# A change to a kernel

A Trainium2 kernel in raw Bass. Each change is traced through the code before it is run; then its result is given, and at the end why.

## The inputs

From the reference program:

~~~python
kernel_name = 'mk_seq_postln_d1_jaxref_r8_0fd8a5'
~~~

The reference program's inputs, by name, type and shape:

~~~text
L0_attn_x: float32 [32, 256, 128]
L0_attn_Ws: float32 [16, 128]
L0_attn_bs: float32 [16]
L0_attn_Wi: float32 [16, 128]
L0_attn_bi: float32 [16]
L0_attn_Wo: float32 [128, 16]
L0_attn_bo: float32 [128]
L0_attn_Wg: float32 [128, 128]
L0_attn_bg: float32 [128]
L0_attn_ln_w: float32 [128]
L0_attn_ln_b: float32 [128]
L0_attn_A: float32 [16, 16]
L0_ffn_gate_w: float32 [8, 128]
L0_ffn_gate_b: float32 [8]
L0_ffn_w1: float32 [8, 128, 176]
L0_ffn_b1: float32 [8, 176]
L0_ffn_w3: float32 [8, 128, 176]
L0_ffn_b3: float32 [8, 176]
L0_ffn_w2: float32 [8, 176, 128]
L0_ffn_b2: float32 [8, 128]
L0_ffn_sw1: float32 [128, 176]
L0_ffn_sb1: float32 [176]
L0_ffn_sw3: float32 [128, 176]
L0_ffn_sb3: float32 [176]
L0_ffn_sw2: float32 [176, 128]
L0_ffn_sb2: float32 [128]
~~~

## The kernel

This version passes the check below. Parts that the changes do not touch are left out, as marked.

~~~python
import concourse.bass as bass
from concourse import mybir
from contextlib import ExitStack
from functools import partial
def rnn_gate_moe_block(nc, x, Ws, bs, Wi, bi, Wo, bo, Wg, bg, ln_w, ln_b, A,
                       gate_w, gate_b, w1, b1, w3, b3, w2, b2, sw1, sb1, sw3, sb3, sw2, sb2, out):
    fp32, bf16, int32 = mybir.dt.float32, mybir.dt.bfloat16, mybir.dt.int32
    ALU, ACT, AX = mybir.AluOpType, mybir.ActivationFunctionType, mybir.AxisListType
    B, S, D = x.shape
    N = A.shape[0]
    E, _, H = w1.shape
    P = 128
    STEPS = 16
    TOK = B * STEPS
    Q = TOK // P
    TILES = S // STEPS
    REST = H - P
    EPS = 1e-5
    FILLER, TAKEN = -2e30, -1e30
    ROUNDER = float(3 * 2 ** 22)
    EARLY = 10
    PAGE, HALF = 2 * P, 2
    PAGES = [-((E * (PAGE - 1) - 2 * TOK * EARLY) // PAGE)]
    PAGES.append((2 * TOK * TILES + E * (PAGE - 1)) // PAGE - PAGES[0])
    PHASES = (EARLY - 1, TILES - 1)
    EARLY_PAGES = (2 * TOK * EARLY + E * (PAGE - 1)) // PAGE
    STRIDE = TOK * TILES + PAGE
    ROW = D + 2
    DEST, GAIN = D, D + 1
    SLOTS_OUT = 2 * TOK * TILES
    W1A, W3A, WB, W2A, W2B, WIDE = 0, P, 2 * P, 3 * P, 4 * P, 5 * P
    BIAS = WB + REST
    REST3 = 64
    NARROW = 66
    ONE, LARGE = 64, 64.0
    AT = dict(load=-56, in_stats=-44, in_rstd=-42, in_scale=-34, in_norm=-23, xnT=-18, xnT_out=-16, gate=-14, gate_out=-12, u=-4,
              ho=16, og=19, ogT=21, x1=23, mid_stats=25, mid_root0=26, mid_root1=27, mid_root2=28,
              mid_norm0=31, mid_norm1=33, second=34, x1T=36, x1T_out=38, logits=42, logits_out=43, shared=39)
    AT_OWN = {
        0: dict(AT, xnT=-19, xnT_out=-17, u=-10, gate=0, gate_out=2),
        1: dict(AT, in_norm=-17, xnT=-12, xnT_out=-11, u=-9, gate=-7, gate_out=-6),
        14: dict(AT, x1=23, mid_stats=24, mid_root0=25, mid_root1=25, mid_root2=26, mid_norm0=27, mid_norm1=28,
                 second=29, x1T=29, x1T_out=30, logits=33, logits_out=33),
        15: dict(AT, og=18, ogT=19, x1=20, mid_stats=20, mid_root0=21, mid_root1=21, mid_root2=22, mid_norm0=23,
                 mid_norm1=24, second=24, x1T=25, x1T_out=26, logits=28, logits_out=28)}
    GROUPS = [(0, 1), (2, 3), (4, 5), (6, 7), (8, 9), (10, 11), (12, 13), (14, 15)]
    ROUTE = dict(top=46, tanh=48, exp=49, score=51, best=53, take=55, choose=57, rank=61, place=63, weigh=66, count=65, table=67, ends=67, sums=72, passed=75, jumped=75, pages=78, rest=80, scatter=66)
    ROUTE_LATE = {
        9: dict(top=46, tanh=47, exp=48, score=50, best=52, take=54, choose=56, rank=61, place=63, weigh=65, count=65, table=67, ends=67, sums=72, passed=75, jumped=75, pages=78, rest=80, scatter=65),
        11: dict(top=46, tanh=48, exp=50, score=52, best=54, take=56, choose=59, rank=65, place=67, weigh=70, count=70, table=71, ends=71, sums=71, passed=71, jumped=71, pages=71, rest=73, scatter=71),
        13: dict(top=44, tanh=45, exp=46, score=46, best=47, take=47, choose=48, rank=49, place=50, weigh=50, count=50, table=50, ends=50, sums=50, passed=50, jumped=50, pages=50, rest=52, scatter=52),
        15: dict(top=28, tanh=28, exp=29, score=29, best=30, take=30, choose=31, rank=32, place=32, weigh=33, count=33, table=34, ends=35, sums=36, passed=37, jumped=38, pages=40, rest=40, scatter=34)}
    RATE = {9: 0.5, 11: 2, 13: 2, 15: 2}
    PAD_AT, PAGES_FROM = 277, 250
    LOOK = 4
    NX, NW, NH, NY, NT, NE, NL, NG, NS, NP, NB = 10, 7, 3, 5, 5, 8, 5, 3, 3, 3, 4
    APART, FILL, AFTER, BETWEEN = 0, 0, 6, 3
    STAGES = ("T", "xT", "w3a", "w1a", "wb", "t3a", "za", "t3b", "zb", "silu", "down", "down_too", "out", "send")
    SPARSE = dict(zip(STAGES, (0, 0, 1, 2, 4, 2, 4, 8, 9, 12, 15, 16, 20, 21)))
    HOLE = dict(zip(STAGES, (0, 0, 1, 1, 2, 2, 3, 3, 4, 5, 7, 7, 9, 10)))
    DENSE = dict(zip(STAGES, (0, 0, 1, 1, 1, 1, 1, 1, 1, 1, 3, 3, 3, 4)))
    def at(what, k):
        return STEPS * k + AT_OWN.get(k, AT)[what]
    def routed(what, b):
        k = GROUPS[b][-1]
        return STEPS * k + ROUTE_LATE.get(k, ROUTE)[what]
    def event(what, n, after=0):
        found = [k for k in range(TILES) if at(what, k) == n - after]
        return found[0] if found else None
    def group(what, n):
        found = [b for b in range(len(GROUPS)) if routed(what, b) == n]
        return found[0] if found else None
    def group_of(k):
        return next(b for b, tiles in enumerate(GROUPS) if k in tiles)
    def closes(b):
        return GROUPS[b][-1] in PHASES
    def phase_of(b):
        return PHASES.index(GROUPS[b][-1])
# ... lines 79 to 82 left out
        for i, unit in enumerate(kept[:FILL]):
# ... lines 84 to 92 left out
        for unit in among + behind:
# ... lines 94 to 96 left out
    UNITS = lay_out_units()
    UNIT_AT = {unit[0]: u for u, unit in enumerate(UNITS)}
    SHARED_UNIT = {unit[2:4]: u for u, unit in enumerate(UNITS) if unit[1] == "shared"}
    UNIT_OF_PAGE = {unit[2]: u for u, unit in enumerate(UNITS) if unit[1] == "page"}
    BASE_PAGE = [0, PAGES[0]]
    LATE = min(k for k in range(TILES) if at("x1T", k) >= STEPS * TILES)
    LATE_GROUP = min(b for b in range(len(GROUPS)) if routed("rank", b) > at("x1", LATE))
    HELD = [(at("x1T", k), at("x1T_out", k) + 1) for k in range(LATE)]
# ... lines 105 to 138 left out
                slot["out"] = max(slot["out"], slot["down_too"])
                slot["send"] = max(slot["send"], slot["out"] + 1)
                for what in STAGES:
                    slot[what] = max(slot[what], old[what])
            slots.append(slot)
            if kind == "page":
                pages.append(slot)
        return slots
    SLOT = lay_out_stages()
    def stage(what, n):
        return [u for u, slot in enumerate(SLOT) if slot[what] == n]
    def units_at(n, *whats):
        return [u for u, slot in enumerate(SLOT) if any(slot[what] == n for what in whats)]
    def pages_at(what, n):
        return [(u, UNITS[u][2]) for u in stage(what, n) if UNITS[u][1] == "page"]
    def page_start(j):
        return UNITS[UNIT_OF_PAGE[j]][0]
    LOAD_AT = []
    for j in range(sum(PAGES)):
        n = page_start(j) - LOOK
        if j >= NW:
            n = max(n, SLOT[UNIT_OF_PAGE[j - NW]]["down_too"])
        if j >= NX:
            n = max(n, SLOT[UNIT_OF_PAGE[j - NX]]["send"])
        LOAD_AT.append(max(n, LOAD_AT[-1]) if LOAD_AT else n)
    SOON, GAP = 6, 4
    STORED = [SLOT[UNIT_OF_PAGE[j - 1]]["send"] for j in (EARLY_PAGES, sum(PAGES))]
    SUM_AT = {k: STORED[0] + 4 + GAP * k if k < SOON else STORED[1] + 4 + 3 * (k - SOON) for k in range(TILES)}
    SUM_SOON = dict(load=-2, add=0, add_too=1, stats=2, stats_too=3, root0=4, root1=5, root2=6, scale=7, norm0=8, norm1=9, store=11)
    SUM_LAST = dict(load=-5, add=0, fold=1, add_too=2, stats=3, stats_too=3, rstd=4, scale=6, norm0=7, norm1=8, store=9)
    def summed(n, what):
        found = [k for k in range(TILES) if n == SUM_AT[k] + (SUM_SOON if k < SOON else SUM_LAST).get(what, END)]
        return found[0] if found else None
    BEGIN, END = -48, max(SUM_AT.values()) + 14
    def scatters(n):
        found = []
        for b, tiles in enumerate(GROUPS):
            first = routed("scatter", b)
            rate = RATE.get(tiles[-1], 0.5)
            if n >= first:
                found += [(b, i) for i in range(2 * Q * len(tiles)) if n == first + int(i / rate)]
        return found
    xv = x.rearrange("b (k tq q) d -> k b tq (q d)", tq=STEPS // Q, q=Q)
    ov = out.rearrange("b (k tq q) d -> k b tq (q d)", tq=STEPS // Q, q=Q)
    with ExitStack() as ctx:
        def sb(name, shape, dt=fp32):
            return ctx.enter_context(nc.sbuf_tensor(name, shape, dt))
        def pb(name, shape=(P, TOK)):
            return ctx.enter_context(nc.psum_tensor(name, list(shape), fp32))
        def sem(name):
            return ctx.enter_context(nc.semaphore(name))
        xs = nc.dram_tensor("xs", (E * STRIDE + PAGE, ROW), fp32).ap()
        ys = nc.dram_tensor("ys", (SLOTS_OUT + PAGE, D), fp32).ap()
        packed = nc.dram_tensor("packed", (E, P, WIDE), fp32).ap()
# ... lines 193 to 227 left out
        NORMS = {"in": 2, "mid": 2, "out": 3}
# ... lines 229 to 233 left out
        J = 2 * Q
# ... lines 235 to 242 left out
        srow, both = sb("srow", [P, J, E]), sb("both", [P, J])
# ... lines 244 to 258 left out
        t3a, t3b = [sb(f"t3a{i}", [P, PAGE]) for i in range(2)], [sb(f"t3b{i}", [REST, PAGE]) for i in range(2)]
        z, hid = [sb(f"z{i}", [P, 2 * PAGE]) for i in range(2)], [sb(f"hid{i}", [P, 2 * PAGE]) for i in range(NH)]
        yp = [sb(f"yp{i}", [P, HALF, D]) for i in range(NY)]
        yl = [weights[:, 0:E, :].rearrange("p e f -> p (e f)")[:, i * 2 * TOK:(i + 1) * 2 * TOK].rearrange(
            "p (q c d) -> p q c d", q=Q, c=2) for i in range(NL)]
        passed, jump = ([wp[i][0:1, 0:PAGES[0] * E].rearrange("p (j e) -> p j e", e=E),
                         weights[0:1, 2 * i:2 * i + 2, :].rearrange("p a f -> p (a f)")[:, 0:PAGES[1] * 2 * E].rearrange("p (j e) -> p j e", e=2 * E)]
                        for i in range(2))
        FOLD = 3
        ysum = [sb(f"ysum{i}", [P, Q - FOLD, D]) for i in range(2)]
        yo, yn = xt[0:4], [xt[4], xn, x1r[0]]
        pu = [pb(f"pu{i}") for i in range(2)]
        pm = pb("pm")
        pt, p1, p3, ph, py = pb("pt"), pb("p1"), pb("p3"), pb("ph"), pb("py")
        po = [pu[0], pu[1], pm, pt]
        def transposer(k):
            return pt if k < LATE else pu[k % 2]
        def ranker(b):
            return pt if b < LATE_GROUP else pu[LATE % 2]
        vectors_loaded, biases_loaded, rows_zeroed = sem("vectors_loaded"), sem("biases_loaded"), sem("rows_zeroed")
        state_weights_loaded, out_weights_loaded = sem("state_weights_loaded"), sem("out_weights_loaded")
        weights_zeroed, weights_loaded, gate_b_loaded = sem("weights_zeroed"), sem("weights_loaded"), sem("gate_b_loaded")
        biases_ready, packed_stored = sem("biases_ready"), sem("packed_stored")
        id_made, const_made, pool_step, consts_ready = sem("id_made"), sem("const_made"), sem("pool_step"), sem("consts_ready")
        setup_dve, setup_tr = sem("setup_dve"), sem("setup_tr")
        state_weights_ready, out_weights_ready = sem("state_weights_ready"), sem("out_weights_ready")
        x_loaded = [sem(f"x_loaded{i}") for i in range(NT)]
        bn_done = {w: sem(f"bn_done_{w}") for w in ("in", "mid", "out")}
        ve_ready = {w: sem(f"ve_ready_{w}") for w in ("in", "mid", "out")}
        mv_ready = {w: sem(f"mv_ready_{w}") for w in ("in", "mid", "out")}
        pool_r, root_step = {w: sem(f"pool_r_{w}") for w in ("in", "out")}, {w: sem(f"root_step_{w}") for w in ("mid", "out")}
# ... lines 290 to 293 left out
        v_ready, second_copied = sem("v_ready"), [sem(f"second_copied{i}") for i in range(NE)]
        half_kept = [sem(f"half_kept{i}") for i in range(NE)]
        x1T_ps, x1T_ready = sem("x1T_ps"), sem("x1T_ready")
        lg_ps, lg_ready, route_step, th_ready = sem("lg_ps"), sem("lg_ready"), sem("route_step"), sem("th_ready")
        held_ready, rank_ps, place_ready, gain_ready = sem("held_ready"), sem("rank_ps"), sem("place_ready"), sem("gain_ready")
        count_ps, table_step, table_ready = sem("count_ps"), sem("table_step"), sem("table_ready")
# ... lines 300 to 303 left out
        xpT_ps, xpT_ready, w3_ps = sem("xpT_ps"), sem("xpT_ready"), sem("w3_ps")
        t3a_ready, t3b_ready = sem("t3a_ready"), sem("t3b_ready")
        za_ready, zb_ready, hid_ready, down_ps = sem("za_ready"), sem("zb_ready"), sem("hid_ready"), sem("down_ps")
        w1_ps, wb_ps = sem("w1_ps"), sem("wb_ps")
        evacuated, y_scattered = sem("evacuated"), [sem(f"y_scattered{i}") for i in range(NY)]
        yl_loaded, ysum_ready, yo_ready = [sem(f"yl_loaded{i}") for i in range(NL)], sem("ysum_ready"), sem("yo_ready")
        po_ps = sem("po_ps")
        out_stored = [sem(f"out_stored{i}") for i in range(3)]
        consts_set = sem("consts_set")
        block = ctx.enter_context(nc.Block())
        def wait(eng, s, v):
            if v > 0:
                eng.wait_ge(s, v)
        def step_cols(t):
            tq, q = divmod(t, Q)
            return slice(q * P + tq, (q + 1) * P, STEPS // Q)
        def x1_rows(k, c):
            first = (k % NE) * 2 * Q + c * Q
            return x1[:, first:first + Q, 0:D]
        def summed_rows(i, q):
            return po[i % 4][:, q * D:(q + 1) * D] if q < FOLD and i >= SOON else yo[i % 4][:, q, :]
        def on_pool(w, turn):
            return turn - SOON if w == "out" else turn
        def of_sum(k):
            return slice(FOLD if k >= SOON else 0, Q)
        def kept_of(k):
            return len(range(k, APART - 1, -NE))
        def x1T_half(k, h):
            return x1T[h][k if h else k % NS][:, :]
        def scattered(b):
            return 16 * 2 * Q * len(GROUPS[b])
        TABLE, ROOT, THIRD = 23, 8, 0.375 ** 0.5
        b_of_phase = [group_of(k) for k in PHASES]
        IDLE = {-19: 12, -10: 4}
        GUESS = float(0x5f3759df)
        def page_done(j):
            return 32 * (j // NY + 1)
        @block.sync
        def _(sp):
            def one_row(v):
                return v.rearrange("(a d) -> a d", a=1)
            def load_x(k):
                if k >= NT:
                    sp.wait_ge(v_ready, k - NT + 1)
                sp.dma_start(xt[k % NT][:, :, :].rearrange("p q d -> p (q d)"), xv[k]).then_inc(x_loaded[k % NT], 16)
            load_x(0)
            for dst, src in ((ws_t, Ws), (wi_t, Wi), (a_t, A), (wg_t, Wg)):
                sp.dma_start(dst[:, :], src).then_inc(state_weights_loaded, 16)
            load_x(1)
            sp.wait_ge(rows_zeroed, 1)
            for dst, src in ((wo_t[:, :], Wo), (gw_t[:, :], gate_w), (woT[N:N + 1, :], one_row(bo))):
                sp.dma_start(dst, src).then_inc(out_weights_loaded, 16)
            load_x(2)
            for r, at, width, src, ssrc in ((0, 0, P, b1[:, 0:P], sb1[0:P]), (1, 0, P, b3[:, 0:P], sb3[0:P]),
                                            (2, 0, REST, b1[:, P:H], sb1[P:H]), (3, REST3, REST, b3[:, P:H], sb3[P:H])):
                sp.dma_start(brow[r * (E + 1):r * (E + 1) + E, at:at + width], src).then_inc(biases_loaded, 16)
                sp.dma_start(brow[r * (E + 1) + E:(r + 1) * (E + 1), at:at + width], one_row(ssrc)).then_inc(biases_loaded, 16)
            sp.dma_start(gb[:, :], gate_b.partition_broadcast(P)).then_inc(gate_b_loaded, 16)
# ... lines 362 to 373 left out
            def pad_behind(e):
                if e == 0:
                    sp.wait_ge(ends_ready, 1)
                end = sp.value_load(page_end[0:1, e:e + 1], min_val=e * STRIDE, max_val=e * STRIDE + TOK * TILES)
                sp.dma_start(xs[bass.ds(end, PAGE), :].rearrange("(p h) f -> p (h f)", h=HALF),
                             pad[:, :, :].rearrange("p h f -> p (h f)")).then_inc(pad_stored, 16)
            def load_page(j, c):
                i = j - BASE_PAGE[c]
                if i == 0:
                    sp.wait_ge(table_ready, c + 1)
                    if c == 1:
                        sp.wait_ge(pad_stored, 16 * (1 + E))
# ... lines 386 to 392 left out
                sp.dma_start(xp[j % NX][:, :, :].rearrange("p h f -> p (h f)"),
                             xs[bass.ds(first, PAGE), :].rearrange("(p h) f -> p (h f)", h=HALF)).then_inc(xp_loaded[j % NX], 16)
                expert = sp.value_load(page_expert[c][0:1, i:i + 1], min_val=0, max_val=E - 1)
                if j >= NW:
                    sp.wait_ge(down_ps, UNIT_OF_PAGE[j - NW] + 1)
                sp.dma_start(wp[j % NW][:, :], packed[bass.ds(expert, 1)].rearrange("a p f -> (a p) f")).then_inc(wp_loaded[j % NW], 16)
            loads = [(LOAD_AT[j], j, c) for c in range(2) for j in range(BASE_PAGE[c], BASE_PAGE[c] + PAGES[c])]
# ... lines 400 to 438 left out
        def _(g):
# ... lines 440 to 445 left out
            def constants():
# ... lines 447 to 449 left out
                g.memset(pad[:, :, GAIN:ROW], 0.0).then_inc(pad_made, 1)
                g.iota(pad[:, :, DEST].bitcast(int32), pattern=[[1, HALF]], base=SLOTS_OUT, channel_multiplier=HALF).then_inc(pad_made, 1)
                g.iota(region_i[:, :], pattern=[[STRIDE // P, E]], base=0, channel_multiplier=0)
                g.iota(at_i[:, :], pattern=[[PAGE, max(PAGES)]], base=0, channel_multiplier=0)
# ... lines 454 to 461 left out
            def rsqrt(w, turn):
                i = turn % NORMS[w]
                g.wait_ge(ve_ready[w], turn + 1)
                wait(g, normed[w], turn - NORMS[w] + 1)
                g.tensor_tensor(out=rstd[w][i][:, :], in0=ve[w][i][:, :], in1=neghalf[:, :], op=ALU.pow).then_inc(pool_r[w], 1)
            def scatter_in(b, i):
# ... lines 468 to 470 left out
                if i == 0:
                    g.wait_ge(gain_ready, b + 1)
                    g.wait_ge(dest_made, GROUPS[b][-1] + 1)
                    for tile in GROUPS[b]:
                        g.wait_ge(second_copied[tile % NE], 16 * (tile // NE + 1))
# ... lines 476 to 479 left out
            def scatter_out(j):
                g.wait_ge(evacuated, UNIT_OF_PAGE[j] + 1)
                for h in range(HALF):
                    g.indirect_dma_start(out=ys[:, :],
                                         out_offset=bass.IndirectOffsetOnAxis(ap=xp[j % NX][:, h, DEST:DEST + 1].bitcast(int32), axis=0),
                                         in_=yp[j % NY][:, h, :], in_offset=None,
                                         bounds_check=SLOTS_OUT - 1, oob_is_err=False).then_inc(y_scattered[j % NY], 16)
# ... lines 487 to 509 left out
        def _(act):
            act.wait_ge(rows_zeroed, 1)
            for r, src in enumerate((bg, ln_w, ln_b, bs, bi)):
                act.dma_start(vrow[r:r + 1, 0:src.shape[0]], src.rearrange("(a d) -> a d", a=1)).then_inc(vectors_loaded, 16)
            act.wait_ge(const_made, 1)
            nc.scalar.activation(primer[:, :], neghalf[:, :], ACT.Silu)
            def normalize(w, turn, src, dst, groups):
                i = turn % NORMS[w]
                act.wait_ge(shift_ready[w], turn + 1)
                for q in groups:
                    ins = nc.scalar.activation(dst[:, q, :], src(q), ACT.Identity, scale=rstd[w][i][:, q:q + 1],
                                               bias=shift[w][i][:, q:q + 1])
                if groups[-1] == Q - 1:
                    ins.then_inc(normed[w], 1)
            def bias_of(u, col, height, base=0):
                if UNITS[u][1] == "shared":
                    return weights[base:base + height, E, BIAS + col:BIAS + col + 1]
                return wp[UNITS[u][2] % NW][base:base + height, BIAS + col:BIAS + col + 1]
            def third_a(u):
                wait(act, za_ready, u - 1)
                act.wait_ge(w3_ps, u + 1)
                nc.scalar.activation(t3a[u % 2][:, :], p3[:, 0:PAGE], ACT.Identity, bias=bias_of(u, 1, P)).then_inc(t3a_ready, 1)
            def third_b(u):
                wait(act, zb_ready, u - 1)
                act.wait_ge(wb_ps, u + 1)
                nc.scalar.activation(t3b[u % 2][:, :], ph[REST3:REST3 + REST, 0:PAGE], ACT.Identity,
                                     bias=bias_of(u, 3, REST, REST3)).then_inc(t3b_ready, 1)
            def silu(u):
                wait(act, down_ps, u - NH + 1)
                act.wait_ge(za_ready, u + 1)
                act.wait_ge(zb_ready, u + 1)
                nc.scalar.activation(hid[u % NH][:, :], z[u % 2][:, :], ACT.Silu).then_inc(hid_ready, 1)
            for n in range(BEGIN, END):
                if n == at("xnT_out", 0):
                    act.wait_ge(state_weights_ready, 1)
                if 0 <= n < STEPS * TILES:
                    k, t = divmod(n, STEPS)
                    c = step_cols(t)
                    act.wait_ge(h_ps, n + 1)
                    nc.scalar.activation(hT[k % 2][0:N, c], pu[k % 2][0:N, c], ACT.Tanh, bias=bu[:, 0:1]).then_inc(h_ready, 1)
                for q in range(Q):
                    k = event("in_norm", n, q)
# ... lines 552 to 554 left out
                for h in range(2):
# ... lines 556 to 570 left out
                    if k is not None:
                        act.wait_ge(x1T_ps, k + 1)
                        if k >= NS and h == 0:
                            act.wait_ge(lg_ps, k - NS + 1)
                            act.wait_ge(wb_ps, SHARED_UNIT[k - NS, 0] + 1)
                        ins = nc.scalar.activation(x1T_half(k, h), transposer(k)[:, cols], ACT.Identity)
                        if h:
                            ins.then_inc(x1T_ready, 1)
                b = group("tanh", n)
                if b is not None:
# ... lines 581 to 583 left out
                for u, j in pages_at("xT", n):
                    act.wait_ge(xpT_ps, j + 1)
                    if j >= NP:
                        act.wait_ge(wb_ps, UNIT_OF_PAGE[j - NP] + 1)
                    nc.scalar.activation(xpT[j % NP][:, :], pt[:, 0:PAGE], ACT.Identity).then_inc(xpT_ready, 1)
                for u in units_at(n, "t3a", "t3b", "silu"):
                    if SLOT[u]["t3a"] == n:
# ... lines 591 to 604 left out
        def _(v):
            count_of = [0]
            def link(ins):
                count_of[0] += 1
                ins.then_inc(setup_dve, 1)
                v.wait_ge(setup_dve, count_of[0])
# ... lines 611 to 620 left out
            def sum_weights():
                v.wait_ge(state_weights_loaded, 16 * 4)
                link(tt(out=wsi_t[:, :], in0=ws_t[:, :], in1=wi_t[:, :], op=ALU.add))
            def state_weights():
                v.wait_ge(setup_tr, 1)
                t = p1
                link(nc.vector.tensor_copy(vcol[:, :], t[:, 320:352]))
                tt(out=bu[:, :], in0=bsc, in1=bic, op=ALU.add)
                nc.vector.tensor_scalar(out=bgh[:, :], in0=bgc, scalar1=0.5, scalar2=None, op0=ALU.mult)
                nc.vector.tensor_copy(wsiT[:, 0:N], t[:, 0:N])
                nc.vector.tensor_copy(wgT[:, :], t[:, 144:144 + D])
                nc.vector.tensor_copy(aT[0:N, 0:N], t[0:N, 272:272 + N]).then_inc(state_weights_ready, 1)
# ... lines 633 to 650 left out
            def expert_biases():
                v.wait_ge(weights_loaded, 16 * 14)
                v.wait_ge(setup_tr, 3)
                nc.vector.tensor_scalar(out=weights[ONE:ONE + 1, :, W2B:W2B + D], in0=weights[ONE:ONE + 1, :, W2B:W2B + D],
                                        scalar1=1.0 / LARGE, scalar2=None, op0=ALU.mult)
                nc.vector.tensor_copy(weights[:, :, BIAS:BIAS + 4],
                                      ph[:, 0:4 * (E + 1)].rearrange("p (r e) -> p e r", r=4)).then_inc(biases_ready, 1)
# ... lines 658 to 677 left out
            def scale(w, turn):
                i = turn % NORMS[w]
                if on_pool(w, turn) < 0:
                    v.wait_ge(root_step[w], ROOT * (turn + 1))
                else:
                    v.wait_ge(pool_r[w], on_pool(w, turn) + 1)
                wait(v, normed[w], turn - NORMS[w] + 1)
                nc.vector.scalar_tensor_tensor(out=shift[w][i][:, :], in0=mv[w][i][:, :, 0], scalar=-1.0,
                                               in1=rstd[w][i][:, :], op0=ALU.mult, op1=ALU.mult).then_inc(shift_ready[w], 1)
# ... lines 687 to 689 left out
                def then(step):
                    v.wait_ge(root_step[w], ROOT * k + step)
# ... lines 692 to 713 left out
            def columns(b):
                return Q * len(GROUPS[b])
            def across(t):
                return t.unsqueeze(2).to_broadcast([P, t.shape[1], E])
            def chained(b, step):
                if step:
                    v.wait_ge(route_step, 22 * b + step)
            def route_top(b):
                j = columns(b)
                v.wait_ge(lg_ready, GROUPS[b][-1] + 1)
                nc.vector.tensor_reduce(out=row["max"][:, 0:j], in_=lg[b % 2][:, 0:j, :], op=ALU.max, axis=AX.X).then_inc(route_step, 1)
                chained(b, 1)
                tt(out=ex8["ls"][:, 0:j, :], in0=lg[b % 2][:, 0:j, :], in1=across(row["max"][:, 0:j]), op=ALU.subtract).then_inc(route_step, 1)
# ... lines 727 to 743 left out
                nc.vector.tensor_reduce(out=row["sum"][:, 0:j], in_=ex8["ex"][:, 0:j, :], op=ALU.add, axis=AX.X).then_inc(route_step, 1)
# ... lines 745 to 753 left out
            def route_best(b):
                j = columns(b)
                chained(b, 11)
                for i in range(j):
                    ins = nc.vector.max(out=top[:, i, :], in_=bz[:, i, 0:E])
                ins.then_inc(route_step, 1)
                chained(b, 12)
                nc.vector.tensor_copy(best[:, 0:j, 0:2], top[:, 0:j, 0:2]).then_inc(route_step, 1)
            def route_take(b):
                j = columns(b)
                chained(b, 13)
                for i in range(j):
                    ins = nc.vector.match_replace(out=taken[:, i, :], in_to_replace=best[:, i, :], in_values=bz[:, i, :], imm_value=TAKEN)
                ins.then_inc(route_step, 1)
# ... lines 768 to 799 left out
                def twice(t):
                    return t.unsqueeze(1).to_broadcast([P, 2, j, E])
# ... lines 802 to 811 left out
            def tabled(step):
                v.wait_ge(table_step, step)
            def pages_of(src, dst, shift, step):
                tabled(step)
                nc.vector.tensor_scalar(out=over[:, :], in0=src, scalar1=1.0 / PAGE, scalar2=shift * (PAGE - 1) / (2 * PAGE),
                                        op0=ALU.mult, op1=ALU.add).then_inc(table_step, 1)
                tabled(step + 1)
                nc.vector.tensor_scalar(out=whole[:, :], in0=over[:, :], scalar1=ROUNDER, scalar2=None, op0=ALU.add).then_inc(table_step, 1)
                tabled(step + 2)
                nc.vector.tensor_scalar(out=dst, in0=whole[:, :], scalar1=-ROUNDER, scalar2=float(PAGE),
                                        op0=ALU.add, op1=ALU.mult).then_inc(table_step, 1)
            def counted(c):
                v.wait_ge(count_ps, c + 1)
                nc.vector.tensor_copy(count[:, :], ranker(b_of_phase[c])[0:1, J * E:J * E + E]).then_inc(table_step, 1)
            def sums(c, rows, step):
                e = E * (c + 1)
                tabled(step)
                tt(out=prod[:, 0:e, 0:e], in0=lower[:, 0:e, 0:e], in1=rows.unsqueeze(1).to_broadcast([1, e, e]), op=ALU.mult).then_inc(table_step, 1)
                tabled(step + 1)
                nc.vector.tensor_reduce(out=upto[:, 0:e], in_=prod[:, 0:e, 0:e], op=ALU.add, axis=AX.X).then_inc(table_step, 1)
            def pass_pages(c, step):
                e, n = E * (c + 1), PAGES[c]
                tabled(step)
                tt(out=passed[c][:, :, :], in0=at_f[:, 0:n].unsqueeze(2).to_broadcast([1, n, e]),
                   in1=upto[:, 0:e].unsqueeze(1).to_broadcast([1, n, e]), op=ALU.is_ge).then_inc(table_step, 1)
            def jump_pages(c, step):
                e, n = E * (c + 1), PAGES[c]
                tabled(step)
                nc.vector.tensor_reduce(out=expert_f[:, 0:n], in_=passed[c][:, :, :], op=ALU.add, axis=AX.X).then_inc(table_step, 1)
                tt(out=jump[c][:, :, :], in0=passed[c][:, :, :], in1=skip[:, 0:e].unsqueeze(1).to_broadcast([1, n, e]), op=ALU.mult).then_inc(table_step, 1)
            def land_pages(c, step):
                n = PAGES[c]
                tabled(step)
                nc.vector.tensor_reduce(out=first_f[:, 0:n], in_=jump[c][:, :, :], op=ALU.add, axis=AX.X).then_inc(table_step, 1)
                tabled(step + 1)
                tt(out=first_f[:, 0:n], in0=first_f[:, 0:n], in1=at_f[:, 0:n], op=ALU.add).then_inc(table_step, 1)
            def table_rows(c):
                if c == 0:
                    counted(0)
                    pages_of(count[:, :], rounded[:, :], -1, 1)
                    tabled(4)
                    nc.vector.tensor_scalar(out=skip[:, 0:E], in0=rounded[:, :], scalar1=-1.0, scalar2=float(STRIDE),
                                            op0=ALU.mult, op1=ALU.add).then_inc(table_step, 1)
                else:
                    v.wait_ge(packed_stored, 16)
                    tabled(TABLE)
                    counted(1)
                    pages_of(count[:, :], rounded[:, :], 1, TABLE + 1)
            def table_ends(c):
                if c:
                    tt(out=end_f[:, :], in0=count[:, :], in1=start_f[:, :], op=ALU.add).then_inc(table_step, 1)
                    tabled(TABLE + 5)
                    nc.vector.tensor_copy(page_end[:, :], end_f[:, :]).then_inc(ends_ready, 1)
                    tt(out=left[:, E:2 * E], in0=rounded[:, :], in1=done2[:, 0:E], op=ALU.subtract).then_inc(table_step, 1)
            def table_sums(c):
                if c == 0:
                    sums(0, rounded[:, :], 5)
                    tabled(7)
                    tt(out=short[:, :], in0=rounded[:, :], in1=upto[:, 0:E], op=ALU.subtract).then_inc(table_step, 1)
                    tabled(8)
                    nc.vector.tensor_scalar(out=room[:, :], in0=short[:, :], scalar1=float(PAGES[0] * PAGE), scalar2=0.0, op0=ALU.add,
                                            op1=ALU.max).then_inc(table_step, 1)
                else:
                    sums(1, left[:, :], TABLE + 6)
                    tt(out=skip[:, 0:E], in0=behind[:, :], in1=left[:, 0:E], op=ALU.subtract).then_inc(table_step, 1)
                    tt(out=skip[:, E:2 * E], in0=behind2[:, :], in1=left[:, E:2 * E], op=ALU.subtract).then_inc(table_step, 1)
                    tabled(TABLE + 10)
                    tt(out=skip[:, E - 1:E], in0=skip[:, E - 1:E], in1=turn0[:, :], op=ALU.add).then_inc(table_step, 1)
            def table_passed(c):
                if c == 0:
                    pass_pages(0, 9)
                    tt(out=done[:, 0:E], in0=room[:, :], in1=rounded[:, :], op=ALU.min).then_inc(table_step, 1)
                else:
                    pass_pages(1, TABLE + 11)
            def table_jumped(c):
                jump_pages(c, TABLE + 12 if c else 11)
            def table_pages(c):
                if c == 0:
# ... lines 890 to 892 left out
                    nc.vector.tensor_scalar(out=page_first[0][:, :], in0=first_f[:, 0:PAGES[0]], scalar1=float(E * STRIDE), scalar2=None,
                                            op0=ALU.min).then_inc(table_ready, 1)
                else:
                    land_pages(1, TABLE + 14)
                    nc.vector.scalar_tensor_tensor(out=expert_f[:, 0:PAGES[1]], in0=passed[1][:, :, E - 1], scalar=-float(E),
                                                   in1=expert_f[:, 0:PAGES[1]], op0=ALU.mult, op1=ALU.add).then_inc(table_step, 1)
                    tabled(TABLE + 17)
                    nc.vector.tensor_scalar(out=page_expert[1][:, :], in0=expert_f[:, 0:PAGES[1]], scalar1=float(E - 1), scalar2=None, op0=ALU.min)
                    nc.vector.tensor_scalar(out=page_first[1][:, :], in0=first_f[:, 0:PAGES[1]], scalar1=done[:, 0:1], scalar2=float(E * STRIDE),
                                            op0=ALU.add, op1=ALU.min).then_inc(table_ready, 1)
            def table_rest(c):
                if c:
                    return
                tabled(15)
                tt(out=rest[:, :], in0=count[:, :], in1=done[:, 0:E], op=ALU.subtract).then_inc(table_step, 1)
                nc.vector.scalar_tensor_tensor(out=behind[:, :], in0=done[:, 1:E + 1], scalar=float(STRIDE), in1=done[:, 0:E],
                                               op0=ALU.add, op1=ALU.subtract).then_inc(table_step, 1)
                pages_of(rest[:, :], left[:, 0:E], 1, 17)
                tabled(20)
                tt(out=done2[:, 0:E], in0=done[:, 0:E], in1=left[:, 0:E], op=ALU.add).then_inc(table_step, 1)
                tabled(21)
                nc.vector.scalar_tensor_tensor(out=behind2[:, :], in0=done2[:, 1:E + 1], scalar=float(STRIDE), in1=done2[:, 0:E],
                                               op0=ALU.add, op1=ALU.subtract).then_inc(table_step, 1)
                nc.vector.tensor_scalar(out=turn0[:, :], in0=done2[:, 0:1], scalar1=-float(E * STRIDE), scalar2=None, op0=ALU.add).then_inc(table_step, 1)
            def packed_of(u):
                return weights[:, E, :] if UNITS[u][1] == "shared" else wp[UNITS[u][2] % NW][:, :]
            def gate_a(u):
                wait(v, hid_ready, u - 1)
                v.wait_ge(t3a_ready, u + 1)
                v.wait_ge(w1_ps, u + 1)
                nc.vector.scalar_tensor_tensor(out=z[u % 2][:, 0:PAGE], in0=p1[:, 0:PAGE], scalar=packed_of(u)[:, BIAS:BIAS + 1],
                                               in1=t3a[u % 2][:, :], op0=ALU.add, op1=ALU.mult).then_inc(za_ready, 1)
            def gate_b(u):
                v.wait_ge(t3b_ready, u + 1)
                nc.vector.scalar_tensor_tensor(out=z[u % 2][0:REST, PAGE:2 * PAGE], in0=ph[0:REST, 0:PAGE],
                                               scalar=packed_of(u)[0:REST, BIAS + 2:BIAS + 3],
                                               in1=t3b[u % 2][:, :], op0=ALU.add, op1=ALU.mult).then_inc(zb_ready, 1)
            def result(u):
                v.wait_ge(down_ps, u + 1)
                y = py[:, 0:PAGE].rearrange("p (h d) -> p h d", h=HALF)
                if UNITS[u][1] == "shared":
                    k, half = UNITS[u][2:4]
                    v.wait_ge(normed["mid"], k + 1)
                    qs = slice(half * HALF, (half + 1) * HALF)
                    if half == 1 and k >= APART:
                        v.wait_ge(half_kept[k % NE], 16 * kept_of(k))
                        own = yb[k][:, qs, :]
                    else:
                        own = x1_rows(k, 0)[:, qs, :]
                    tt(out=yb[k][:, qs, :], in0=y, in1=own, op=ALU.add).then_inc(evacuated, 1)
                else:
                    j = UNITS[u][2]
                    if j >= NY:
                        v.wait_ge(y_scattered[j % NY], page_done(j - NY))
                    tt(out=yp[j % NY][:, :, :], in0=y, in1=xp[j % NX][:, :, GAIN].unsqueeze(2).to_broadcast([P, HALF, D]),
                       op=ALU.mult).then_inc(evacuated, 1)
            for n in range(BEGIN, END):
                if n == -35:
# ... lines 951 to 972 left out
                if k is not None:
                    v.wait_ge(ogT_ps, k + 1)
                    wait(v, normed["mid"], k - 1)
                    nc.vector.scalar_tensor_tensor(out=x1r[k % 2][:, :, :], in0=xt[k % NT][:, :, :], scalar=4.0,
                                                   in1=pu[k % 2][:, :].rearrange("p (q d) -> p q d", q=Q),
                                                   op0=ALU.mult, op1=ALU.add).then_inc(v_ready, 1)
                k = event("mid_stats", n)
                if k is not None:
                    v.wait_ge(v_ready, k + 1)
                    moments("mid", lambda q: x1r[k % 2][:, q, :], k)
                for part in range(3):
# ... lines 984 to 1005 left out
                if k is not None:
# ... lines 1007 to 1009 left out
                    nc.vector.tensor_copy(lg[b % 2][:, t * Q:(t + 1) * Q, :],
                                          pm[:, 0:Q * E].rearrange("p (q e) -> p q e", q=Q)).then_inc(lg_ready, 1)
                for what, part in (("top", route_top), ("exp", route_exp), ("score", route_score), ("best", route_best),
                                   ("take", route_take), ("choose", route_choose), ("place", route_place), ("weigh", route_weigh)):
# ... lines 1014 to 1061 left out
        def _(pe):
# ... lines 1063 to 1070 left out
            def other_weights():
                pe.wait_ge(out_weights_loaded, 16 * 3)
                nc.tensor.transpose(p3[0:N, 16:16 + D], wo_t[:, :], ident[:, :])
                nc.tensor.transpose(p3[:, 288:288 + E], gw_t[:, :], ident[0:E, 0:E]).then_inc(setup_tr, 1)
                pe.wait_ge(biases_loaded, 16 * 8)
                nc.tensor.transpose(ph[:, 0:4 * (E + 1)], brow[:, :], ident[0:4 * (E + 1), 0:4 * (E + 1)]).then_inc(setup_tr, 1)
            def four_transposes(bank, src, s):
                for q in range(Q):
                    ins = nc.tensor.transpose(bank[:, q * P:(q + 1) * P], src(q), ident[:, :])
                ins.then_inc(s, 1)
# ... lines 1081 to 1088 left out
                nc.tensor.matmul(bank[:, 0:w], tri[:, :], flat, start=True, stop=False, skip_group_check=True)
                nc.tensor.matmul(bank[:, 0:w], ones[:, :], region[:, :].unsqueeze(1).to_broadcast([P, groups, E]),
                                 start=False, stop=False, skip_group_check=True)
                if b:
                    nc.tensor.matmul(bank[:, 0:w], ones[:, :], held[1 - b % 2][:, :].unsqueeze(1).to_broadcast([P, groups, E]),
                                     start=False, stop=False, skip_group_check=True)
                for s in range(1, groups):
                    ins = nc.tensor.matmul(bank[:, s * E:w], ones[:, :], flat[:, 0:w - s * E], start=False, stop=(s == groups - 1),
                                           skip_group_check=True)
                ins.then_inc(rank_ps, 1)
            def unit_of(u):
                kind, a, g = UNITS[u][1:4]
                if kind == "shared":
                    return weights[:, E, :], x1T_half(a, g)
                return wp[a % NW][:, :], xpT[a % NP][:, :]
            def up_w3(u):
                kind, a = UNITS[u][1:3]
                w, src = unit_of(u)
                if u == 0:
                    pe.wait_ge(biases_ready, 1)
                if kind == "shared":
                    pe.wait_ge(x1T_ready, a + 1)
                else:
                    pe.wait_ge(wp_loaded[a % NW], 16 * (a // NW + 1))
                    pe.wait_ge(xpT_ready, a + 1)
                wait(pe, t3a_ready, u)
                nc.tensor.matmul(p3[:, 0:PAGE], w[:, W3A:W3A + P], src, start=True, stop=True).then_inc(w3_ps, 1)
            def up_w1(u):
                w, src = unit_of(u)
                wait(pe, za_ready, u)
                nc.tensor.matmul(p1[:, 0:PAGE], w[:, W1A:W1A + P], src, start=True, stop=True).then_inc(w1_ps, 1)
            def up_rest(u):
                w, src = unit_of(u)
                wait(pe, zb_ready, u)
                nc.tensor.matmul(ph[:, 0:PAGE], w[:, WB:WB + P], src, start=True, stop=True).then_inc(wb_ps, 1)
            def down(u, h):
                w = unit_of(u)[0]
                wait(pe, evacuated, u)
                pe.wait_ge(hid_ready, u + 1)
                o = py[:, h * D:(h + 1) * D]
                nc.tensor.matmul(o, hid[u % NH][:, h * P:(h + 1) * P], w[:, W2A:W2A + D], start=True, stop=False)
                ins = nc.tensor.matmul(o, hid[u % NH][:, PAGE + h * P:PAGE + (h + 1) * P], w[:, W2B:W2B + D], start=False, stop=True)
                if h == HALF - 1:
                    ins.then_inc(down_ps, 1)
            def first_after(what, then, k):
                return sum(at(what, i) < at(then, k) for i in range(TILES))
            def transposer_free(n):
                wait(pe, x1T_ready, sum(at("x1T", k) < n for k in range(LATE)))
                wait(pe, place_ready, sum(routed("rank", b) < n for b in range(LATE_GROUP)))
                if any(routed("count", b) < n for b in range(LATE_GROUP) if closes(b)):
                    pe.wait_ge(table_step, 1)
                wait(pe, xpT_ready, sum(slot["T"] < n for slot, unit in zip(SLOT, UNITS) if unit[1] == "page"))
            def late_bank_free(n):
                pe.wait_ge(v_ready, LATE + 1)
                if at("x1T", LATE) < n:
                    pe.wait_ge(x1T_ready, LATE + 1)
                wait(pe, place_ready, sum(routed("rank", b) < n for b in range(len(GROUPS))))
            def hold_clock(times):
                for _ in range(times):
                    nc.tensor.matmul(py[:, 0:PAGE], ones[:, :], ones[:, :].unsqueeze(1).to_broadcast([P, HALF, P]), start=True, stop=True)
            def last_sum(k):
                i = k
                if i == SOON:
                    pe.wait_ge(v_ready, TILES)
                    pe.wait_ge(lg_ready, TILES)
                    pe.wait_ge(xpT_ready, sum(PAGES))
                    pe.wait_ge(table_ready, 2)
                    pe.wait_ge(x1T_ready, TILES)
                pe.wait_ge(yl_loaded[i % NL], 16 * (i // NL + 1))
                pe.wait_ge(evacuated, max(SHARED_UNIT[k, h] for h in range(HALF)) + 1)
                wait(pe, normed["out"], i - 3)
                bank = po[i % 4][:, 0:FOLD * D].rearrange("p (q d) -> p q d", q=FOLD)
                nc.tensor.matmul(bank, ident[:, :], yl[i % NL][:, 0:FOLD, 0, :], start=True, stop=False)
                nc.tensor.matmul(bank, ident[:, :], yl[i % NL][:, 0:FOLD, 1, :], start=False, stop=False)
                nc.tensor.matmul(bank, ident[:, :], yb[k][:, 0:FOLD, :], start=False, stop=True).then_inc(po_ps, 1)
            first_down = SLOT[0]["down"]
            for n in range(BEGIN, END):
                if n < first_down:
                    hold_clock(IDLE.get(n, 0) if n < 0 else 2 if n < 16 else 1)
                if n == 1:
                    other_weights()
                if 0 <= n < STEPS * TILES:
                    k, t = divmod(n, STEPS)
                    before = hT[k % 2 if t else 1 - k % 2][:, step_cols((t - 1) % STEPS)]
                    wait(pe, h_ready, n)
                    nc.tensor.matmul(pu[k % 2][0:NARROW, step_cols(t)], aT[:, :], before, start=False, stop=True,
                                     skip_group_check=True).then_inc(h_ps, 1)
                for u in units_at(n, "down", "down_too"):
                    if SLOT[u]["down"] == n:
# ... lines 1178 to 1181 left out
                if k is not None:
                    pe.wait_ge(normed["in"], k + 1)
                    wait(pe, lg_ready, first_after("logits", "xnT", k))
                    wait(pe, gate_ready, first_after("gate", "xnT", k))
                    four_transposes(pm, lambda q: xn[:, q, :], xnT_ps)
# ... lines 1187 to 1191 left out
                if k is not None:
                    nc.tensor.matmul(pm[:, PAGE:TOK], wgT[:, :], xnT[k % 2][:, PAGE:TOK], start=True, stop=True).then_inc(gate_ps, 1)
                k = event("u", n)
                if k is not None:
                    pe.wait_ge(xnT_ready, k + 1)
                    if k == 0:
                        pe.wait_ge(state_weights_ready, 1)
                    wait(pe, v_ready, k - 1)
                    nc.tensor.matmul(pu[k % 2][:, 0:PAGE], wsiT[:, :], xnT[k % 2][:, 0:PAGE], start=True, stop=True, skip_group_check=True)
                k = event("u", n, 1)
# ... lines 1202 to 1210 left out
                if k is not None:
                    nc.tensor.matmul(pu[k % 2][:, PAGE:TOK], woT[:, :], hT[k % 2][:, PAGE:TOK], start=True, stop=True).then_inc(ho_ps, 1)
                k = event("ogT", n)
                if k is not None:
# ... lines 1215 to 1217 left out
                if k is not None:
# ... lines 1219 to 1223 left out
                    else:
                        pe.wait_ge(v_ready, k + 1)
                    four_transposes(transposer(k), lambda q: x1_rows(k, 0)[:, q, :], x1T_ps)
                k = event("logits", n)
                if k is not None:
                    pe.wait_ge(x1T_ready, k + 1)
                    pe.wait_ge(gate_ready, first_after("gate", "logits", k))
                    wait(pe, lg_ready, k)
                    for q in range(Q):
                        ins = nc.tensor.matmul(pm[:, q * E:(q + 1) * E], x1T_half(k, q // HALF)[:, q % HALF * P:(q % HALF + 1) * P], gwT[:, :],
# ... lines 1234 to 1267 left out
_INS = ["x", "Ws", "bs", "Wi", "bi", "Wo", "bo", "Wg", "bg", "ln_w", "ln_b", "A"]
_FFN = ["gate_w", "gate_b", "w1", "b1", "w3", "b3", "w2", "b2", "sw1", "sb1", "sw3", "sb3", "sw2", "sb2"]
def kernel(**inputs):
# ... lines 1271 to 1276 left out
    for name in [f"L0_attn_{n}" for n in _INS] + [f"L0_ffn_{n}" for n in _FFN]:
        a = _np.ascontiguousarray(inputs[name])
        arrays[f"in_{name}"] = a
        args.append(nc.dram_tensor(f"in_{name}", a.shape, _mybir.dt.from_np(a.dtype), kind="ExternalInput").ap())
    shape = arrays["in_L0_attn_x"].shape
    args.append(nc.dram_tensor("out", shape, _mybir.dt.float32, kind="ExternalOutput").ap())
# ... lines 1283 to 1286 left out
~~~

## The check

Each version is built for the chip and then run in the instruction-level simulator with its race detector on. The run must end, and the outputs must be finite and agree with the reference within bounds. A version can fail by a data race, a semaphore race, a deadlock, NaN or inf, wrong values, a read of memory that it has not written, or a refusal by the build. The simulator fills memory that was never written with NaN and refuses most reads of bytes that still belong to an earlier tile.

## Change 1, to the kernel above

~~~diff
--- before.py
+++ after.py
@@ -320,6 +320,9 @@
         def x1_rows(k, c):
             first = (k % NE) * 2 * Q + c * Q
             return x1[:, first:first + Q, 0:D]
+        def turn_of(bank, u):
+            first = u % 2 * PAGE
+            return bank[:, first:first + PAGE]
         def summed_rows(i, q):
             return po[i % 4][:, q * D:(q + 1) * D] if q < FOLD and i >= SOON else yo[i % 4][:, q, :]
         def on_pool(w, turn):
@@ -528,11 +531,11 @@
             def third_a(u):
                 wait(act, za_ready, u - 1)
                 act.wait_ge(w3_ps, u + 1)
-                nc.scalar.activation(t3a[u % 2][:, :], p3[:, 0:PAGE], ACT.Identity, bias=bias_of(u, 1, P)).then_inc(t3a_ready, 1)
+                nc.scalar.activation(t3a[u % 2][:, :], turn_of(p3, u), ACT.Identity, bias=bias_of(u, 1, P)).then_inc(t3a_ready, 1)
             def third_b(u):
                 wait(act, zb_ready, u - 1)
                 act.wait_ge(wb_ps, u + 1)
-                nc.scalar.activation(t3b[u % 2][:, :], ph[REST3:REST3 + REST, 0:PAGE], ACT.Identity,
+                nc.scalar.activation(t3b[u % 2][:, :], turn_of(ph, u)[REST3:REST3 + REST, :], ACT.Identity,
                                      bias=bias_of(u, 3, REST, REST3)).then_inc(t3b_ready, 1)
             def silu(u):
                 wait(act, down_ps, u - NH + 1)
@@ -920,16 +923,16 @@
                 wait(v, hid_ready, u - 1)
                 v.wait_ge(t3a_ready, u + 1)
                 v.wait_ge(w1_ps, u + 1)
-                nc.vector.scalar_tensor_tensor(out=z[u % 2][:, 0:PAGE], in0=p1[:, 0:PAGE], scalar=packed_of(u)[:, BIAS:BIAS + 1],
+                nc.vector.scalar_tensor_tensor(out=z[u % 2][:, 0:PAGE], in0=turn_of(p1, u), scalar=packed_of(u)[:, BIAS:BIAS + 1],
                                                in1=t3a[u % 2][:, :], op0=ALU.add, op1=ALU.mult).then_inc(za_ready, 1)
             def gate_b(u):
                 v.wait_ge(t3b_ready, u + 1)
-                nc.vector.scalar_tensor_tensor(out=z[u % 2][0:REST, PAGE:2 * PAGE], in0=ph[0:REST, 0:PAGE],
+                nc.vector.scalar_tensor_tensor(out=z[u % 2][0:REST, PAGE:2 * PAGE], in0=turn_of(ph, u)[0:REST, :],
                                                scalar=packed_of(u)[0:REST, BIAS + 2:BIAS + 3],
                                                in1=t3b[u % 2][:, :], op0=ALU.add, op1=ALU.mult).then_inc(zb_ready, 1)
             def result(u):
                 v.wait_ge(down_ps, u + 1)
-                y = py[:, 0:PAGE].rearrange("p (h d) -> p h d", h=HALF)
+                y = turn_of(py, u).rearrange("p (h d) -> p h d", h=HALF)
                 if UNITS[u][1] == "shared":
                     k, half = UNITS[u][2:4]
                     v.wait_ge(normed["mid"], k + 1)
@@ -1111,21 +1114,21 @@
                 else:
                     pe.wait_ge(wp_loaded[a % NW], 16 * (a // NW + 1))
                     pe.wait_ge(xpT_ready, a + 1)
-                wait(pe, t3a_ready, u)
-                nc.tensor.matmul(p3[:, 0:PAGE], w[:, W3A:W3A + P], src, start=True, stop=True).then_inc(w3_ps, 1)
+                wait(pe, t3a_ready, u - 1)
+                nc.tensor.matmul(turn_of(p3, u), w[:, W3A:W3A + P], src, start=True, stop=True).then_inc(w3_ps, 1)
             def up_w1(u):
                 w, src = unit_of(u)
-                wait(pe, za_ready, u)
-                nc.tensor.matmul(p1[:, 0:PAGE], w[:, W1A:W1A + P], src, start=True, stop=True).then_inc(w1_ps, 1)
+                wait(pe, za_ready, u - 1)
+                nc.tensor.matmul(turn_of(p1, u), w[:, W1A:W1A + P], src, start=True, stop=True).then_inc(w1_ps, 1)
             def up_rest(u):
                 w, src = unit_of(u)
-                wait(pe, zb_ready, u)
-                nc.tensor.matmul(ph[:, 0:PAGE], w[:, WB:WB + P], src, start=True, stop=True).then_inc(wb_ps, 1)
+                wait(pe, zb_ready, u - 1)
+                nc.tensor.matmul(turn_of(ph, u), w[:, WB:WB + P], src, start=True, stop=True).then_inc(wb_ps, 1)
             def down(u, h):
                 w = unit_of(u)[0]
-                wait(pe, evacuated, u)
+                wait(pe, evacuated, u - 1)
                 pe.wait_ge(hid_ready, u + 1)
-                o = py[:, h * D:(h + 1) * D]
+                o = turn_of(py, u)[:, h * D:(h + 1) * D]
                 nc.tensor.matmul(o, hid[u % NH][:, h * P:(h + 1) * P], w[:, W2A:W2A + D], start=True, stop=False)
                 ins = nc.tensor.matmul(o, hid[u % NH][:, PAGE + h * P:PAGE + (h + 1) * P], w[:, W2B:W2B + D], start=False, stop=True)
                 if h == HALF - 1:
~~~

### Trace

1. Hunks in order.
 - `turn_of(bank, u)`: new helper giving columns `u % 2 * PAGE` to `+PAGE` of a PSUM tensor.
 - `third_a`, `third_b`: the ACT reads of `p3` and `ph` move to the turn's half.
 - `gate_a`, `gate_b`, `result`: the DVE reads of `p1`, `ph`, `py` move to the turn's half.
 - `up_w3`, `up_w1`, `up_rest`: the PE writes of `p3`, `p1`, `ph` move to the half; the waits on `t3a_ready`, `za_ready`, `zb_ready` fall from `u` to `u - 1`.
 - `down`: the write of `py` moves to the half; the wait on `evacuated` falls from `u` to `u - 1`.
 No buffer, semaphore or increment is added.

2. Shapes. `PAGE = 2 * P` = 256. `pb` allocates `(P, TOK)` fp32. `Q = TOK // P`, shared units use two halves of `HALF` = 2 groups, and the PSUM copy for `x1T_half` is taken over two column ranges, so Q = 4 and TOK = 512. One tensor is 512 × 4 = 2048 bytes per partition, exactly one bank. The eight tensors `pu0, pu1, pm, pt, p1, p3, ph, py` fill the eight banks. Even u gets columns 0:256, odd u gets 256:512. Both are in bounds, and both are in the same bank.

3. Operands. `turn_of(ph, u)[REST3:REST3 + REST, :]` starts at partition 64 as before. Each matmul output is 256 columns inside one bank; `down` writes `h * D` inside the half. Engines and memories are unchanged. The helper stands in the enclosing scope before the engine blocks use it. Nothing here is illegal.

4. Are values in a half overwritten too soon? For `p3`: u = 0 writes 0:256 with no wait; u = 1 has `wait(pe, t3a_ready, 0)`, skipped, and writes 256:512; u = 2 waits for 1, which is `third_a(0)` done, before rewriting 0:256. A middle u = 40 waits for 39, so `third_a(38)` is done. The same counts hold for `za_ready`, `zb_ready` and `evacuated`, each incremented once per unit. Byte-level reuse is closed by these waits.

5. Do `start=True` flags clear a live accumulation? The Trainium skill's PSUM page says a first matmul clears written-bits across the whole bank, without touching data. In `p1`, `p3`, `ph` each group is one matmul with start and stop. In `py` each group is two adjacent PE matmuls, start then stop, and PE runs them in order. No open group is cut, so finished data in the other half remains.

6. Old data in the upper halves: setup used `p1` columns up to 352 and `p3` columns 288 up. The first unit has `pe.wait_ge(biases_ready, 1)`, and that increment comes from the DVE's `expert_biases`. The full order of the setup copies is partly left out, so nothing is concluded from them. Data for each half is written by the unit's matmul before `w3_ps`, `w1_ps`, `wb_ps` or `down_ps` admits its reader.

7. SBUF reuse: `third_a` still has `wait(act, za_ready, u - 1)` for `t3a[u % 2]`, `gate_a` still has `wait(v, hid_ready, u - 1)` for `z[u % 2]`, and `silu` still waits `down_ps` for `hid`. These close by themselves. Waits were only lowered, so no new cycle arises.

8. Question: can PE write one half while a reader is in the other half of the same bank? The skill's PSUM page states that a TensorE write and a VectorE or ScalarE read on one bank × quadrant collide even at disjoint columns, and that the hardware does not arbitrate. Take `p1`, u = 0 and 1. `gate_a(0)` starts after `w1_ps >= 1` and reads columns 0:256 on all partitions. `up_w1(1)` formerly had `za_ready >= 1`, meaning `gate_a(0)` done. It now has `wait(pe, za_ready, 0)`, which emits nothing. It writes columns 256:512 of the same partitions and bank.

9. Could another PE wait order them? For general u, before `up_w1(u + 1)` PE passes `up_w3(u + 1)` with `t3a_ready >= u`, giving only `third_a(u - 1)`; its own new wait gives `za_ready >= u`, that is `gate_a(u - 1)`. `up_rest` gives `zb_ready >= u - 1` for the earlier unit. `down(u)`, through `hid_ready >= u + 1` and so `silu(u)`, does prove `gate_a(u)` done.

10. Is `down(u)` ahead of `up_w1(u + 1)` on the PE queue? DENSE has `w1a` 1 and `down` 3; SPARSE has 2 and 15. The unit spacing is in left-out lines, but pipelining units is the purpose of the stages, with `NH` = 3 hidden buffers and two `t3a` buffers. With a spacing under 2 dense slots or 13 sparse ones, `up_w1(u + 1)` comes first.

11. Recurrent steps: `wait(pe, h_ready, n)` ties PE to the ACT tanh of the preceding step. That can cover an older `third_a` on ACT's FIFO, so step 8's argument is weaker for `p3` before step 256. It need not cover the DVE's `gate_a(u)`, since ACT depends on that only at `silu(u)`, a much later stage. After step 256 the tanh chain is gone as well.

12. Other banks: `ph` is read by ACT then DVE, and `up_rest(u + 1)` now waits only for `gate_b(u - 1)`. For `py`, `down(u + 1)` waits `evacuated >= u`, so `result(u)` on DVE may read its half while PE writes the other. `hid_ready >= u + 2` need not cover `result(u)`. The same conflict exists there.

13. Weighing: bytes, accumulation, shapes and waits for reuse hold, so wrong values or a hang are not indicated. The forecast is a PSUM bank conflict between a PE write and a DVE or ACT read, most plainly `up_w1(u + 1)` against `gate_a(u)` in `p1`. The remaining doubt is the hidden unit spacing and how strictly disjoint columns of one bank are judged.

Verdict before the run: it fails with a data race (chance of passing: 14 in 100).

### Result

The version failed with a data race.

~~~text
PsumBankConflict: PSUM bank conflict (core 0): Activation READ(p3) and the earlier PE WRITE(p3) both use PSUM bank 5, partitions 0-31, and nothing orders them: the earlier instruction is PE instruction #837 and engine Activation is only synchronized with PE instructions through #831.
Prior Instruction I-10421 :  PE Matmult wait:S[t3a_ready]>=13 out=[dt.float32@p3_set:[[512, 128], [1, 256]]] in=[dt.float32@xpT1_set:[[256, 128], [1, 256]], dt.float32@wp1_set+128:[[640, 128], [1, 128]]] start_tensor_calc=True stop_tensor_calc=True tile_size=(128, 128) tile_position=(0, 0)  update:S[w3_ps]++1
Current Instruction I-4680 : ACT Activation wait:S[w3_ps]>=14 out=[dt.float32@t3a1_set:[[256, 128], [1, 256]]] in=[dt.float32@p3_set+256:[[512, 128], [1, 256]], dt.float32@wp0_set+305:[[640, 128], [1, 1]], 1, 0] func=ActivationFunctionType.Identity  update:S[t3a_ready]++1
~~~

## Trying a fix

Step 8 found this bank conflict, met here in `p3` rather than `p1`: `up_w3(14)`, admitted by `t3a_ready` >= 13, writes columns 0:256 while `third_a(13)`, admitted by `w3_ps` >= 14, reads from column 256. The other lowered waits of step 12 carry the same slip.

~~~diff
--- before.py
+++ after.py
@@ -321,4 +321,6 @@
             first = (k % NE) * 2 * Q + c * Q
             return x1[:, first:first + Q, 0:D]
+        def turn_bank(u, part):
+            return (p1 if u % 2 else p3)[:, part * PAGE:(part + 1) * PAGE]
         def turn_of(bank, u):
             first = u % 2 * PAGE
@@ -532,5 +534,6 @@
                 wait(act, za_ready, u - 1)
                 act.wait_ge(w3_ps, u + 1)
-                nc.scalar.activation(t3a[u % 2][:, :], turn_of(p3, u), ACT.Identity, bias=bias_of(u, 1, P)).then_inc(t3a_ready, 1)
+                act.wait_ge(w1_ps, u + 1)
+                nc.scalar.activation(t3a[u % 2][:, :], turn_bank(u, 0), ACT.Identity, bias=bias_of(u, 1, P)).then_inc(t3a_ready, 1)
             def third_b(u):
                 wait(act, zb_ready, u - 1)
@@ -924,5 +927,5 @@
                 v.wait_ge(t3a_ready, u + 1)
                 v.wait_ge(w1_ps, u + 1)
-                nc.vector.scalar_tensor_tensor(out=z[u % 2][:, 0:PAGE], in0=turn_of(p1, u), scalar=packed_of(u)[:, BIAS:BIAS + 1],
+                nc.vector.scalar_tensor_tensor(out=z[u % 2][:, 0:PAGE], in0=turn_bank(u, 1), scalar=packed_of(u)[:, BIAS:BIAS + 1],
                                                in1=t3a[u % 2][:, :], op0=ALU.add, op1=ALU.mult).then_inc(za_ready, 1)
             def gate_b(u):
@@ -1115,17 +1118,17 @@
                     pe.wait_ge(wp_loaded[a % NW], 16 * (a // NW + 1))
                     pe.wait_ge(xpT_ready, a + 1)
-                wait(pe, t3a_ready, u - 1)
-                nc.tensor.matmul(turn_of(p3, u), w[:, W3A:W3A + P], src, start=True, stop=True).then_inc(w3_ps, 1)
+                wait(pe, za_ready, u - 1)
+                nc.tensor.matmul(turn_bank(u, 0), w[:, W3A:W3A + P], src, start=True, stop=True).then_inc(w3_ps, 1)
             def up_w1(u):
                 w, src = unit_of(u)
                 wait(pe, za_ready, u - 1)
-                nc.tensor.matmul(turn_of(p1, u), w[:, W1A:W1A + P], src, start=True, stop=True).then_inc(w1_ps, 1)
+                nc.tensor.matmul(turn_bank(u, 1), w[:, W1A:W1A + P], src, start=True, stop=True).then_inc(w1_ps, 1)
             def up_rest(u):
                 w, src = unit_of(u)
-                wait(pe, zb_ready, u - 1)
+                wait(pe, zb_ready, u)
                 nc.tensor.matmul(turn_of(ph, u), w[:, WB:WB + P], src, start=True, stop=True).then_inc(wb_ps, 1)
             def down(u, h):
                 w = unit_of(u)[0]
-                wait(pe, evacuated, u - 1)
+                wait(pe, evacuated, u)
                 pe.wait_ge(hid_ready, u + 1)
                 o = turn_of(py, u)[:, h * D:(h + 1) * D]
~~~

Even units now use bank `p3` for both first products, and odd units use `p1`. `third_a(u)` waits for both writes, `gate_a(u)` follows it, and `up_w3(u + 2)` waits for `gate_a(u)`; alternate units keep the lowered depth. Full waits close `ph` and `py`, whose stages are too far apart to share banks this way. The main risk is a deadlock from ACT's added `w1_ps` wait, since the exact queue order is partly left out; the stage tables make it unlikely. Chance of passing: 84 in 100.

The patched version passed the check.

The run confirms that the patched version passes; it was not run on a chip. The patch cures the fault: neighbouring units use different banks for `p1` and `p3`. It gives up the overlap of `third_a(u)` with `up_w1(u)`, and the lowered waits for `ph` and `py`, whose alternating halves now gain nothing. No run tested those restored waits alone. That their stages lie too far apart is a guess at left-out lines.

## Why change 1 failed

The deciding rule, in the message and on the Trainium skill's PSUM page, is that a TensorE write and another engine's access must be ordered when they share a bank and 32-partition quadrant, whatever the columns. Before the change, `wait(pe, t3a_ready, u)` put the previous unit's `third_a` ahead of each write to `p3`.

A chip would be harmed whenever the accesses overlap in time: the skill page measures `PSUM_COLLISION` and wrong reads for a TensorE write against a ScalarE read at disjoint columns.

The trace in hindsight. The forecast was right. Step 8 decided it, by setting the halved bank against the bank-and-quadrant rule. One clause of step 11 is false: ACT depends on `gate_a(u)` not only at `silu(u)` but also at `third_a(u + 2)`, through `wait(act, za_ready, u - 1)`. That activation first needs `up_w3(u + 2)`, so the forecast does not rest on the clause. The run met the fault first between PE and Activation, where step 13 had put `p1` and DVE most plainly; the trace had kept the Activation reader open.

The message settles step 13's doubt about disjoint columns. Steps 6 and 10 rested on left-out lines. The further conflicts of steps 8 and 12 in `p1`, `ph` and `py` were not shown by a run of their own. The patched version orders all of them: by unit parity for the banks `p1` and `p3`, and by waits for the previous unit in `ph` and `py`.

To carry over. When a PSUM tensor that lies in one bank is split into halves to double-buffer it and the reuse waits are lowered by one unit, check that the reader of one half is still ordered against the matmul writing the other. Disjoint columns do not separate two engines in one bank and quadrant.
